# Cross-attention, causal grouped-query self-attention with gating, and top-1 expert feed-forward

A Trainium2 kernel in raw Bass, and a series of changes to it. Each change is traced through the code, then its result is given.

For each of four batches the kernel projects the context, then loops over eight 128-row tiles for cross-attention and the q, k, v projection, and then over the same tiles for causal self-attention, gating, normalisation and router logits. The Tensor engine does transposes and matmuls into PSUM, the Scalar engine exponentials and PSUM copies, the Vector engine elementwise work and reductions, and GpSimd masks, powers and the indirect gather. After all 32 tiles the Vector engine computes each token's expert and sorted place, a loop over `MT` sorted tiles runs the expert matmuls, and a last loop adds the gathered results to the saved base rows. Named semaphores count tiles between engines, `Own.link` makes the Vector engine wait for its own earlier instruction, and DMA semaphores count 16 per transfer. The last two expert blocks of `W1` hold `q_hat` and `y0` until all self-attention tiles are done.

## The inputs

The reference program's inputs, by name, type and shape:

~~~text
x: float32 [4, 1024, 256]
ctx_1024: float32 [4, 154, 256]
L0_xattn_Wq: float32 [256, 256]
L0_xattn_bq: float32 [256]
L0_xattn_Wk: float32 [256, 256]
L0_xattn_bk: float32 [256]
L0_xattn_Wv: float32 [256, 256]
L0_xattn_bv: float32 [256]
L0_xattn_Wo: float32 [256, 256]
L0_xattn_bo: float32 [256]
L0_ffn_ln1_w: float32 [256]
L0_ffn_ln2_w: float32 [256]
L0_ffn_Wq: float32 [256, 256]
L0_ffn_bq: float32 [256]
L0_ffn_Wk: float32 [256, 64]
L0_ffn_bk: float32 [64]
L0_ffn_Wv: float32 [256, 64]
L0_ffn_bv: float32 [64]
L0_ffn_qn_w: float32 [16]
L0_ffn_kn_w: float32 [16]
L0_ffn_Wg: float32 [16, 16]
L0_ffn_bg: float32 [16]
L0_ffn_Wo: float32 [256, 256]
L0_ffn_bo: float32 [256]
L0_ffn_Wr: float32 [256, 8]
L0_ffn_br: float32 [8]
L0_ffn_W1: float32 [8, 256, 1024]
L0_ffn_b1: float32 [8, 1024]
L0_ffn_W2: float32 [8, 512, 256]
L0_ffn_b2: float32 [8, 256]
~~~

## The kernel

This version passes the check below. Parts that the changes do not touch are left out, as marked.

~~~python
import numpy as np
import concourse.bass as bass
from concourse import mybir
from contextlib import ExitStack
fp32 = mybir.dt.float32
bf16 = mybir.dt.bfloat16
i32 = mybir.dt.int32
u32 = mybir.dt.uint32
ALU = mybir.AluOpType
ACT = mybir.ActivationFunctionType
AX = mybir.AxisListType
P = 128
B, S, D = 4, 1024, 256
C = 154
CR = C - P
KR = 32
H, HD = 16, 16
KV = 4
HQ = H // KV
ST = S // P
T = B * ST
NE, HID = 8, 512
MT = T + NE - 1
PARTS = 6
RS = PARTS * HD
QKV = D + 2 * KV * HD
NH2 = H + KV
EPS_LN, EPS_RMS = 1e-5, 1e-6
SCALE = HD ** -0.5
Q_SLOTS = ((0, 3), (3, 5), (5, 6))
K_SLOTS = ((0, 3, 5), (1, 4), (2,))
def build(nc, a, out):
    ctx = ExitStack()
    with ctx:
        def sb(name, shape, dt=fp32):
            return ctx.enter_context(nc.sbuf_tensor(name, shape, dt))
        def ps(name, shape, dt=fp32):
            return ctx.enter_context(nc.psum_tensor(name, shape, dt))
        def sem(name):
            return ctx.enter_context(nc.semaphore(name))
        h2_dram = nc.dram_tensor("h2_rows", (T, P, D), fp32, kind="Internal").ap()
        base_dram = nc.dram_tensor("base_rows", (T, P, D), fp32, kind="Internal").ap()
        xs_dram = nc.dram_tensor("sorted_rows", (MT * P, D), fp32, kind="Internal").ap()
        ys_dram = nc.dram_tensor("sorted_results", (MT * P, D), fp32, kind="Internal").ap()
# ... lines 45 to 60 left out
        rope_s = sb("rope_s", [P, ST, HD])
        W1 = sb("W1", [P, NE, 2, 2 * HID])
        W2 = sb("W2", [P, NE, HID // P, D])
        b1_parts = sb("b1_parts", [P, 2 * HID], bf16)
        b2_parts = sb("b2_parts", [P, D], bf16)
        pick = sb("pick", [P, NE, P], bf16)
        bshift = sb("bshift", [P, 1])
        upper = sb("upper", [P, P])
# ... lines 69 to 72 left out
        ctxT = sb("ctxT", [P, 2, C])
        Kx = sb("Kx", [P, H, P + KR], bf16)
        Vx = sb("Vx", [P, H, 32])
        Vr = sb("Vr", [P, H // 4, P])
# ... lines 77 to 83 left out
        rest = sb("rest", [P, D])
        q_tok = sb("q_tok", [P, H, RS], bf16)
        Qst = sb("Qst", [P, H, P], bf16)
        mx = sb("mx", [P, H])
        nmx = sb("nmx", [P, 2, H], bf16)
        E = [sb(f"E{i}", [P, 1024]) for i in range(3)]
        oT = sb("oT", [P, 512])
        rsum = sb("rsum", [P, H])
        on = sb("on", [P, D])
        onT = sb("onT", [P, 2, P])
        y0_q = W1[:, NE - 2:].rearrange("p e k n -> p (e k n)")
        y0 = W1[:, NE - 1].rearrange("p k (j n) -> p (k j) n", n=D)
        hh = sb("hh", [P, D])
        sq = sb("sq", [P, NH2 * HD])
        ss = sb("ss", [P, 1])
        qkv = sb("qkv", [P, QKV])
        hs = sb("hs", [P, NH2])
        h_rs = sb("h_rs", [P, NH2])
        safe = sb("safe", [P, NH2])
        minus_half = sb("minus_half", [P, NH2])
# ... lines 104 to 107 left out
        rb = sb("rb", [P, NH2 * HD])
        q_hat = W1[:, NE - 2].rearrange("p k (j n) -> p (k j) n", n=D)
        ks_tok = sb("ks_tok", [P, KV, RS + 1], bf16)
        qs_tok = sb("qs_tok", [P, H, RS + 1], bf16)
        Kst = sb("Kst", [P, KV, S], bf16)
        Va = sb("Va", [P, ST, KV, 32])
        gt = sb("gt", [P, 2 * P])
        x2 = sb("x2", [P, D])
        base = sb("base", [P, D])
        h2 = sb("h2", [P, D])
        logits = sb("logits", [P, T, NE])
        ps_u = [ps(f"ps_u{i}", [P, 1024]) for i in range(3)]
        ps_o = ps("ps_o", [P, 512])
        ps_z = ps("ps_z", [P, 512])
        onehot = sb("onehot", [P, T, NE])
        ev_ = sb("ev_", [P, T, NE])
# ... lines 124 to 133 left out
        expert = sb("expert", [P, MT], i32)
        rows, got, fin = ([xb[:, n + i] for i in range(2)] for n in (0, 2, 4))
        xr, yr = xb[:, 6], xb[:, 7]
        names = {}
        def ev(name):
            if name not in names:
                names[name] = sem(name)
            return names[name]
        s_w = sem("s_w")
        s_big = sem("s_big")
        s_ctx = sem("s_ctx")
        s_x = sem("s_x")
        s_st = sem("s_st")
        s_zero = sem("s_zero")
        s_ld = [sem(f"s_ld{i}") for i in range(2)]
        s_sc = [sem(f"s_sc{i}") for i in range(2)]
        s_xr = sem("s_xr")
        s_yr = sem("s_yr")
        s_bl = [sem(f"s_bl{i}") for i in range(2)]
        s_gt = [sem(f"s_gt{i}") for i in range(2)]
        s_out = [sem(f"s_out{i}") for i in range(2)]
        STAGE = 1 if "dbg_h2" in a else 9
        which_f = y0_q[RS:P, 0:H * (P + KR)]
        pick_f = y0_q[:, 3072:3072 + NE * P]
        small = [
            (identf[:], a["identf"]),
            (upper[:], a["upper"]), (ones[:], a["ones"]),
            (count_e[:], a["count_e"].to_broadcast([P, NE])),
            (tile_row[:], a["tile_row"].to_broadcast([P, MT])),
            (w_qkv[:], a["w_qkv"].rearrange("(k p) n -> p k n", p=P)),
            (w_o[:], a["L0_ffn_Wo"].rearrange("(k p) n -> p k n", p=P)),
            (w_gate[:], a["w_gate"]), (b_gate[:], a["b_gate"]),
            (w_r[:], a["L0_ffn_Wr"].rearrange("(k p) n -> p k n", p=P)),
            (b_qkv[:], a["b_qkv"].to_broadcast([P, QKV])),
            (b_o[:], a["bo"].to_broadcast([P, D])),
            (b_r[:], a["br"].to_broadcast([P, NE])),
            (ln1[:], a["ln1"].to_broadcast([P, D])),
            (ln2[:], a["ln2"].to_broadcast([P, D])),
            (qk_w[:].rearrange("p h d -> p (h d)"), a["qk_w"].to_broadcast([P, NH2 * HD])),
            (rope_c[:], a["rope_c"].rearrange("(j p) d -> p j d", p=P)),
            (rope_s[:], a["rope_s"].rearrange("(j p) d -> p j d", p=P)),
            (which_f, a["which_head"]),
            (pick_f, a["pick"]),
            (E[0][:], a["b1_rows"]),
            (E[1][:, 0:D], a["b2_rows"]),
        ]
        for n in range(4):
            small.append((xw[:, n], a["xw"][n].rearrange("(k p) n -> p k n", p=P)))
            small.append((xbias[:, n, :], a["xb"][n:n + 1, :].to_broadcast([P, D])))
        NW = len(small)
        N_CLEARED = 14
        N_CTX, N_X, N_SELF = 12, 22, ST * 7
        class Own:
            def __init__(self, eng, sem_, base):
                self.eng, self.sem, self.n, self.base = eng, sem_, 0, base
            def link(self, ins):
                ins.then_inc(self.sem, 1)
                self.n += 1
                self.eng.wait_ge(self.sem, self.base + self.n)
        s_alone = sem("s_alone")
        def alone(eng):
            eng.sem_inc(s_alone, 1)
        block = ctx.enter_context(nc.Block())
        @block.sync
        def _(sp):
# ... lines 199 to 202 left out
            for e in range(NE - 2):
                sp.dma_start(W1[:, e], a["L0_ffn_W1"][e].rearrange("(k p) n -> p k n", p=P)).then_inc(s_big, 16)
            for e in range(NE):
                sp.dma_start(W2[:, e], a["L0_ffn_W2"][e].rearrange("(k p) n -> p k n", p=P)).then_inc(s_big, 16)
# ... lines 207 to 211 left out
            for b in range(B):
# ... lines 213 to 215 left out
                    sp.wait_ge(ev("base"), b * ST)
                    sp.dma_start(xb[:], a["x"][b * S:(b + 1) * S].rearrange("(j p) n -> p j n", p=P)).then_inc(s_x, 16)
                with sp.Fori(b * ST, (b + 1) * ST) as t:
                    sp.wait_ge(ev("base"), t + 1)
                    sp.dma_start(base_dram[bass.ds(t, 1)].rearrange("a p n -> p (a n)"), base[:]).then_inc(s_st, 16)
                    sp.wait_ge(ev("h2"), t + 1)
                    sp.dma_start(h2_dram[bass.ds(t, 1)].rearrange("a p n -> p (a n)"), h2[:]).then_inc(s_st, 16)
            if STAGE == 1:
                sp.wait_ge(s_st, 32 * (T + 1))
                sp.wait_ge(ev("logits"), T)
                sp.dma_start(a["dbg_h2"], h2_dram).then_inc(s_out[0], 16)
                sp.dma_start(a["dbg_base"], base_dram).then_inc(s_out[0], 16)
                sp.dma_start(a["dbg_log"], logits[:]).then_inc(s_out[0], 16)
                sp.wait_ge(s_out[0], 48)
                return
            sp.wait_ge(ev("x2"), T)
            for e in range(NE - 2, NE):
                sp.dma_start(W1[:, e], a["L0_ffn_W1"][e].rearrange("(k p) n -> p k n", p=P)).then_inc(s_big, 16)
            for t in range(T):
                if t >= 2:
                    sp.wait_ge(s_sc[t % 2], 16 * (t // 2))
                if t == 0:
                    sp.wait_ge(s_st, 32 * (T + 1))
                sp.dma_start(rows[t % 2], h2_dram[t]).then_inc(s_ld[t % 2], 16)
            for i in range(2):
                sp.wait_ge(s_sc[i], 16 * (T // 2))
            with sp.Fori(0, MT) as m:
                sp.wait_ge(ev("rowsT_ps"), m + 1)
                sp.dma_start(xr, xs_dram[bass.ds(m * P, P)]).then_inc(s_xr, 16)
                sp.wait_ge(ev("y_rows"), m + 1)
                sp.dma_start(ys_dram[bass.ds(m * P, P)], yr).then_inc(s_yr, 16)
            for t in range(T):
                if t >= 2:
                    sp.wait_ge(ev("summed"), t - 1)
                sp.dma_start(rows[t % 2], base_dram[t]).then_inc(s_bl[t % 2], 16)
                if t >= 1:
                    sp.wait_ge(ev("summed"), t)
                    sp.dma_start(out[(t - 1) * P:t * P], fin[(t - 1) % 2]).then_inc(s_out[(t - 1) % 2], 16)
            sp.wait_ge(ev("summed"), T)
            sp.dma_start(out[(T - 1) * P:T * P], fin[(T - 1) % 2]).then_inc(s_out[(T - 1) % 2], 16)
            for i in range(2):
                sp.wait_ge(s_out[i], 16 * (T // 2))
        @block.gpsimd
        def _(pool):
            pool.memset(zero_rows[:], 0.0).then_inc(ev("zeros"), 1)
            n = 0
            for dst in (Vx[:], Vr[:], Va[:], Kx[0:RS, :, P:P + KR], b1_parts[:], b2_parts[:]):
                pool.memset(dst, 0.0).then_inc(ev("cleared"), 1)
                n += 1
                pool.wait_ge(ev("cleared"), n)
            pool.memset(minus_half[:], -0.5).then_inc(ev("cleared"), 1)
            n += 1
            for dst in (Vx[:, :, HD:HD + 1], Va[:, :, :, HD:HD + 1], ks_tok[:, :, RS:RS + 1],
                        *(Vr[32 * q:32 * q + CR, :, 32 * q + HD:32 * q + HD + 1] for q in range(4))):
                pool.memset(dst, 1.0).then_inc(ev("cleared"), 1)
# ... lines 271 to 273 left out
            def root(ready, n, k, dst, src, eps, done):
                w = dst.shape[1]
                pool.wait_ge(ev(ready), n)
                alone(pool)
                pool.tensor_scalar(safe[:, 0:w], src, eps, None, ALU.add).then_inc(ev("safe"), 1)
                pool.wait_ge(ev("safe"), k + 1)
                pool.tensor_tensor(dst, safe[:, 0:w], minus_half[:, 0:w], ALU.pow).then_inc(ev(done), 1)
            with pool.Fori(0, B) as b:
# ... lines 282 to 287 left out
                for j in range(ST):
                    for half in range(2):
                        u = j * (j + 1) + 2 * j + half
                        pool.wait_ge(ev("u_probs"), b * (ST * (ST + 1)) + u + 1)
                        alone(pool)
                        e3 = E[u % 3][:].rearrange("p (h n) -> p h n", n=P)
                        pool.affine_select(out=e3, in_=e3, compare_op=ALU.is_ge, fill=0.0, base=0,
# ... lines 295 to 305 left out
            for t in range(T):
                if t >= 2:
                    pool.wait_ge(ev("summed"), t - 1)
                pool.indirect_dma_start(out=got[t % 2], out_offset=None, in_=ys_dram,
                                        in_offset=bass.IndirectOffsetOnAxis(ap=place[:, t:t + 1], axis=0)).then_inc(s_gt[t % 2], 16)
        @block.tensor
        def _(pe):
            pe.sem_inc(ev("rowsT_ps"), 1)
            def ctx_tiles(b):
                pe.wait_ge(s_ctx, b * 16 + 16)
                for w, o in ((1, 0), (2, 256)):
                    for k in range(2):
                        mm = pe.matmul(ps_u[0][:, o:o + D], ctxT[:, k, 0:P], xw[:, w, k], start=(k == 0), stop=(k == 1), skip_group_check=True)
                for k in range(2):
                    pe.matmul(ps_u[0][0:CR, 512:512 + D], ctxT[:, k, P:C], xw[:, 1, k], start=(k == 0), stop=(k == 1))
                for q in range(4):
                    for k in range(2):
                        mm = pe.matmul(ps_u[1][32 * q:32 * q + CR, 0:D], ctxT[:, k, P:C], xw[:, 2, k],
                                       start=(k == 0), stop=(k == 1))
                mm.then_inc(ev("ctx_proj"), 1)
                for n, rows in ((0, P), (1, CR)):
                    pe.wait_ge(ev("k_split"), b * 2 + n + 1)
                    alone(pe)
                    ub = ps_u[2][:].bitcast(bf16)
                    for h in range(H):
                        mm = pe.transpose(ub[0:RS, h * P:h * P + rows], q_tok[0:rows, h, :], identb[0:rows, 0:rows])
                    mm.then_inc(ev("k_turned"), 1)
            def cross_tile(t):
                pe.wait_ge(ev("xn"), t + 1)
                for k in range(2):
                    mm = pe.transpose(ps_z[:, k * P:(k + 1) * P], xn[:, k * P:(k + 1) * P], identf[:])
                mm.then_inc(ev("xnT_ps"), 1)
                pe.wait_ge(ev("xnT"), t + 1)
                for k in range(2):
                    mm = pe.matmul(ps_z[:, 256:512], xnT[:, k], xw[:, 0, k], start=(k == 0), stop=(k == 1))
                mm.then_inc(ev("q_ps"), 1)
                pe.wait_ge(ev("q_split"), t + 1)
                ub = ps_u[0][:].bitcast(bf16)
                for h in range(H):
                    mm = pe.transpose(ub[0:RS, h * P:(h + 1) * P], q_tok[:, h, :], identb[:])
                mm.then_inc(ev("q_turned"), 1)
                pe.wait_ge(ev("q_stack"), t + 1)
                for h in range(H):
                    c, r = h // 3, h % 3
                    dst = ps_u[(c // 2 + 1) % 3][:, (c % 2) * 512 + r * C:(c % 2) * 512 + r * C + C]
                    mm = pe.matmul(dst, Qst[0:RS, h], Kx[0:RS, h, 0:C], start=True, stop=True, skip_group_check=True)
                    if r == 2 or h == H - 1:
                        mm.then_inc(ev("s_rows"), 1)
                pe.wait_ge(ev("shift"), t + 1)
                pe.transpose(ps_z[:].bitcast(bf16)[RS:P, 0:P], nmx[:].rearrange("p a h -> p (a h)"), identb[:], tile_position=(0, RS)).then_inc(ev("shiftT_ps"), 1)
                pe.wait_ge(ev("shiftT"), t + 1)
                for h in range(H):
                    mm = pe.matmul(ps_u[h // 8][:, (h % 8) * P:(h % 8 + 1) * P], Kx[:, h, 0:P], Qst[:, h], start=True, stop=True, skip_group_check=True)
                    if h % 8 == 7:
                        mm.then_inc(ev("s_keys"), 1)
                for h in range(H):
                    q, g = h % 4, h // 4
                    mm = pe.matmul(ps_u[2][32 * q:32 * q + 32, g * P:(g + 1) * P], Kx[:, h, P:P + KR], Qst[:, h],
                                   start=True, stop=True, skip_group_check=True)
                mm.then_inc(ev("s_keys"), 1)
                for h in range(H):
                    q, g = h % 4, h // 4
                    if h % 8 == 0:
                        pe.wait_ge(ev("probs"), t * 3 + h // 8 + 1)
                    pe.matmul(ps_o[32 * q:32 * q + 32, g * P:(g + 1) * P], Vx[:, h], E[h // 8][:, (h % 8) * P:(h % 8 + 1) * P],
                              start=(g == 0), stop=False, skip_group_check=True)
                pe.wait_ge(ev("probs"), t * 3 + 3)
                for g in range(4):
                    mm = pe.matmul(ps_o[:, g * P:(g + 1) * P], Vr[:, g], E[2][:, g * P:(g + 1) * P], start=False, stop=True, skip_group_check=True)
                mm.then_inc(ev("oT_ps"), 1)
                pe.wait_ge(ev("oT"), t + 1)
                for g in range(4):
                    mm = pe.transpose(ps_o[:, g * P:(g + 1) * P], oT[:, g * P:(g + 1) * P], identf[:])
                mm.then_inc(ev("o_ps"), 1)
                pe.wait_ge(ev("on"), t + 1)
                for k in range(2):
                    mm = pe.transpose(ps_z[:, k * P:(k + 1) * P], on[:, k * P:(k + 1) * P], identf[:])
                mm.then_inc(ev("onT_ps"), 1)
                pe.wait_ge(ev("onT"), t + 1)
                for k in range(2):
                    mm = pe.matmul(ps_z[:, 256:512], onT[:, k], xw[:, 3, k], start=(k == 0), stop=(k == 1))
                mm.then_inc(ev("xo_ps"), 1)
            def qkv_tile(t, j):
                pe.wait_ge(ev("hh"), t + 1)
                for k in range(2):
                    mm = pe.transpose(ps_z[:, k * P:(k + 1) * P], hh[:, k * P:(k + 1) * P], identf[:])
                mm.then_inc(ev("hT_ps"), 1)
                pe.wait_ge(ev("hT"), t + 1)
                for k in range(2):
                    mm = pe.matmul(ps_o[:, 0:QKV], xnT[:, k], w_qkv[:, k], start=(k == 0), stop=(k == 1))
                mm.then_inc(ev("qkv_ps"), 1)
                pe.wait_ge(ev("ks_split"), t + 1)
                zb = ps_z[:].bitcast(bf16)
                for g in range(KV):
                    mm = pe.transpose(zb[0:RS + 1, g * P:(g + 1) * P], ks_tok[:, g, :], identb[:])
                mm.then_inc(ev("ks_turned"), 1)
# ... lines 402 to 408 left out
            def units(b, j):
# ... lines 410 to 412 left out
                def scores(u):
# ... lines 414 to 416 left out
                    for g in (2 * half, 2 * half + 1):
                        mm = pe.matmul(ps_u[(base + u) % 3][:, (g % 2) * 512:(g % 2) * 512 + 512],
                                       Kst[0:RS + 1, g, i * P:(i + 1) * P], Qst[0:RS + 1, HQ * g:HQ * g + HQ].rearrange("p h n -> p (h n)"),
                                       start=True, stop=True)
                    mm.then_inc(ev("u_scores"), 1)
# ... lines 422 to 437 left out
            def tail_self(t):
                pe.wait_ge(ev("so_T"), t + 1)
                for g in range(4):
                    mm = pe.transpose(ps_o[:, g * P:(g + 1) * P], oT[:, g * P:(g + 1) * P], identf[:])
                mm.then_inc(ev("so_ps"), 1)
                pe.wait_ge(ev("so_n"), t + 1)
                for k in range(2):
                    mm = pe.transpose(ps_z[:, k * P:(k + 1) * P], on[:, k * P:(k + 1) * P], identf[:])
                mm.then_inc(ev("soT_ps"), 1)
                pe.wait_ge(ev("soT"), t + 1)
                pe.matmul(ps_z[:, 256:512], w_gate[:], onT[:].rearrange("p k n -> p (k n)"), start=True, stop=True).then_inc(ev("gate_ps"), 1)
                pe.wait_ge(ev("gated"), t + 1)
                for k in range(2):
                    mm = pe.matmul(ps_z[:, 0:256], gt[:, k * P:(k + 1) * P], w_o[:, k], start=(k == 0), stop=(k == 1))
                mm.then_inc(ev("wo_ps"), 1)
                pe.wait_ge(ev("h2"), t + 1)
                for k in range(2):
                    mm = pe.transpose(ps_z[:, 256 + k * P:256 + (k + 1) * P], h2[:, k * P:(k + 1) * P], identf[:])
                mm.then_inc(ev("h2T_ps"), 1)
                pe.wait_ge(ev("h2T"), t + 1)
                for k in range(2):
                    mm = pe.matmul(ps_z[:, 0:NE], xnT[:, k], w_r[:, k], start=(k == 0), stop=(k == 1))
                mm.then_inc(ev("logit_ps"), 1)
            pe.wait_ge(s_w, NW * 16)
            with pe.Fori(0, B) as b:
                ctx_tiles(b)
                pe.wait_ge(ev("k_ready"), b * 2 + 2)
                alone(pe)
                with pe.Fori(0, ST) as j:
                    cross_tile(b * ST + j)
                    qkv_tile(b * ST + j, j)
                pe.wait_ge(ev("ks_stack"), b * ST + ST)
                for j in range(ST):
                    prep_self(b, j)
                    units(b, j)
                    tail_self(b * ST + j)
            if STAGE == 1:
# ... lines 475 to 481 left out
            with pe.Fori(0, MT) as m:
                alone(pe)
                e = pe.value_load(expert[0:1, bass.ds(m, 1)], min_val=0, max_val=NE - 1)
                pe.wait_ge(s_xr, 16 * m + 16)
                for k in range(2):
                    mm = pe.transpose(ps_z[:, k * P:(k + 1) * P], xr[:, k * P:(k + 1) * P], identf[:])
                mm.then_inc(ev("rowsT_ps"), 1)
                pe.wait_ge(ev("rowsT"), m + 1)
                for half in (1, 0):
                    dst = ps_u[0][:, half * HID:(half + 1) * HID]
                    for k in range(2):
                        w = W1[:, bass.ds(e, 1), k, half * HID:(half + 1) * HID].rearrange("p a n -> p (a n)")
                        pe.matmul(dst, xnT[:, k], w, start=(k == 0), stop=False)
                    mm = pe.matmul(dst, pick[:, bass.ds(e, 1), :].rearrange("p a n -> p (a n)"), b1_parts[:, half * HID:(half + 1) * HID], start=False, stop=True)
                    mm.then_inc(ev("u_ps"), 1)
                pe.wait_ge(ev("act"), m + 1)
                for k in range(4):
                    mm = pe.transpose(ps_o[:, k * P:(k + 1) * P], E[2][:, k * P:(k + 1) * P], identf[:])
                mm.then_inc(ev("actT_ps"), 1)
                pe.wait_ge(ev("actT"), m + 1)
                for k in range(4):
                    w = W2[:, bass.ds(e, 1), k].rearrange("p a n -> p (a n)")
                    pe.matmul(ps_u[1][:, 0:D], E[1][:, k * P:(k + 1) * P], w, start=(k == 0), stop=False)
                pe.matmul(ps_u[1][:, 0:D], pick[:, bass.ds(e, 1), :].rearrange("p a n -> p (a n)"), b2_parts[:], start=False, stop=True).then_inc(ev("y_ps"), 1)
        @block.scalar
        def _(act):
            def copy(dst, src, name):
                act.activation(dst, src, ACT.Copy).then_inc(ev(name), 1)
            def cross_tile(t):
                act.wait_ge(ev("xnT_ps"), t + 1)
                copy(xnT[:].rearrange("p k n -> p (k n)"), ps_z[:, 0:256], "xnT")
                for u in range(3):
                    act.wait_ge(ev("s_keys"), t * 3 + u + 1)
                    n = 1024 if u < 2 else 512
                    act.activation(E[u][:, 0:n], ps_u[u][:, 0:n], ACT.Exp).then_inc(ev("probs"), 1)
                act.wait_ge(ev("oT_ps"), t + 1)
                copy(oT[:], ps_o[:], "oT")
                act.wait_ge(ev("onT_ps"), t + 1)
                copy(onT[:].rearrange("p k n -> p (k n)"), ps_z[:, 0:256], "onT")
            def qkv_tile(t, y):
                act.wait_ge(ev("y0"), t + 1)
                act.activation(sq[:, 0:D], y, ACT.Square, scale=D ** -0.5, accum_out=ss[:]).then_inc(ev("y0_ss"), 1)
                act.wait_ge(ev("hT_ps"), t + 1)
                copy(xnT[:].rearrange("p k n -> p (k n)"), ps_z[:, 0:256], "hT")
# ... lines 526 to 535 left out
            def tail_self(t):
                act.wait_ge(ev("soT_ps"), t + 1)
                copy(onT[:].rearrange("p k n -> p (k n)"), ps_z[:, 0:256], "soT")
                act.wait_ge(ev("gate_ps"), t + 1)
                act.activation(gt[:], ps_z[:, 256:512], ACT.Exp, bias=nb_gate[:], scale=-1.0).then_inc(ev("gate_exp"), 1)
                act.wait_ge(ev("x2"), t + 1)
                act.activation(sq[:, 0:D], x2[:], ACT.Square, scale=D ** -0.5, accum_out=ss[:]).then_inc(ev("x2_ss"), 1)
# ... lines 543 to 561 left out
        def _(dve):
# ... lines 563 to 578 left out
            Q = dict(hi=(slice(0, 3),), mid=(slice(3, 5),), lo=(slice(5, 6),))
            K = dict(hi=(slice(0, 4, 3), slice(5, 6)), mid=(slice(1, 5, 3),), lo=(slice(2, 3),))
            def ctx_tiles(b):
                own = Own(dve, ev("d_ctx"), b * N_CTX)
                dve.wait_ge(ev("ctx_proj"), b + 1)
                v3 = lambda ap: ap.rearrange("p (h d) -> p h d", d=HD)
                own.link(tt(Vx[:, :, 0:HD], v3(ps_u[0][:, 256:512]), v3(xbias[:, 2]), ALU.add))
                for q in range(4):
                    r = slice(32 * q, 32 * q + CR)
                    vr = Vr[r, :, 32 * q:32 * q + HD]
                    own.link(tt(vr, v3(ps_u[1][r, 0:D])[:, q:H:4], v3(xbias[r, 2])[:, q:H:4], ALU.add)) if q == 3 else \
                        tt(vr, v3(ps_u[1][r, 0:D])[:, q:H:4], v3(xbias[r, 2])[:, q:H:4], ALU.add)
                for n, (rows, col, at) in enumerate(((P, 0, 0), (CR, 512, P))):
                    own.link(tt(qf[0:rows], ps_u[0][0:rows, col:col + D], xbias[0:rows, 1], ALU.add))
                    parts(own, q_tok, rows, H, qf[0:rows], 1.0, done="k_split", **K)
                    dve.wait_ge(ev("k_turned"), b * 2 + n + 1)
                    ub = ps_u[2][:].bitcast(bf16).rearrange("p (h n) -> p h n", n=P)
                    i = dve.tensor_copy(Kx[0:RS, :, at:at + rows], ub[0:RS, :, 0:rows])
                    i.then_inc(ev("k_ready"), 1)
                assert own.n == N_CTX, own.n
# ... lines 599 to 605 left out
            def cross_tile(own, t, j):
                row = lambda buf: buf[:, bass.ds(j, 1), :].rearrange("p a n -> p (a n)")
                norm(own, row(xb), xn[:], 2 * t + 1).then_inc(ev("xn"), 1)
                dve.wait_ge(ev("q_ps"), t + 1)
                own.link(tt(qf[:], ps_z[:, 256:512], xbias[:, 0], ALU.add))
                parts(own, q_tok, P, H, qf[:], SCALE, done="q_split", **Q)
                dve.wait_ge(ev("q_turned"), t + 1)
                ub = ps_u[0][:].bitcast(bf16)
                dve.tensor_copy(Qst[0:RS].rearrange("p h n -> p (h n)"), ub[0:RS, :]).then_inc(ev("q_stack"), 1)
                for c in range(6):
                    n = 3 if c < 5 else 1
                    dve.wait_ge(ev("s_rows"), t * 6 + c + 1)
                    src = ps_u[(c // 2 + 1) % 3][:, (c % 2) * 512:(c % 2) * 512 + n * C].rearrange("p (h n) -> p h n", n=C)
                    i = dve.tensor_reduce(out=mx[:, 3 * c:3 * c + n], in_=src, axis=AX.X, op=ALU.max)
                own.link(i)
                own.link(ts(nmx[:, 0], mx[:], -1.0, None, ALU.mult))
                stt(nmx[:, 1], mx[:], -1.0, nmx[:, 0], ALU.mult, ALU.subtract).then_inc(ev("shift"), 1)
                dve.wait_ge(ev("shiftT_ps"), t + 1)
                own.link(dve.tensor_copy(nmT[RS:P, 0, :], ps_z[:].bitcast(bf16)[RS:P, 0:P]))
                dve.tensor_copy(Qst[RS:P], nmT[RS:P].to_broadcast([P - RS, H, P])).then_inc(ev("shiftT"), 1)
                normalise(own, "o_ps", "on", t)
                dve.wait_ge(ev("xo_ps"), t + 1)
                own.link(tt(row(xb), row(xb), ps_z[:, 256:512], ALU.add))
                own.link(tt(row(xb), row(xb), xbias[:, 3], ALU.add))
                norm(own, row(xb), row(y0), 2 * t + 2).then_inc(ev("y0"), 1)
# ... lines 631 to 643 left out
            def qkv_tile(own, t, j):
                row = lambda buf: buf[:, bass.ds(j, 1), :].rearrange("p a n -> p (a n)")
                dve.wait_ge(ev("y0_rs"), t + 1)
                stt(hh[:], row(y0), rs_row[:], ln1[:], ALU.mult, ALU.mult).then_inc(ev("hh"), 1)
                dve.wait_ge(ev("qkv_ps"), t + 1)
                own.link(tt(qkv[:], ps_o[:, 0:QKV], b_qkv[:], ALU.add))
                dve.tensor_copy(Va[:, bass.ds(j, 1), :, 0:HD].rearrange("p a g d -> p (a g) d"), qkv[:, NH2 * HD:].rearrange("p (g d) -> p g d", d=HD))
                n = NH2 * HD
                own.link(stt(sq[:, 0:n], qkv[:, 0:n], 1.0 / HD, qkv[:, 0:n], ALU.mult, ALU.mult))
                dve.tensor_reduce(out=hs[:], in_=sq[:, 0:n].rearrange("p (h d) -> p h d", d=HD), axis=AX.X, op=ALU.add).then_inc(ev("h_ms"), 1)
                h3 = lambda buf: buf[:, 0:n].rearrange("p (h d) -> p h d", d=HD)
                cb = rope_c[:, bass.ds(j, 1), :].to_broadcast([P, NH2, HD])
                tt(h3(ra), h3(qkv), cb, ALU.mult)
                for half in range(2):
                    o, f = half * (HD // 2), (1 - half) * (HD // 2)
                    sn = rope_s[:, bass.ds(j, 1), o:o + HD // 2].to_broadcast([P, NH2, HD // 2])
                    i = tt(h3(rb)[:, :, o:o + HD // 2], h3(qkv)[:, :, f:f + HD // 2], sn, ALU.mult)
                own.link(i)
                own.link(tt(ra[:], ra[:], rb[:], ALU.add))
                dve.wait_ge(ev("h_rs"), t + 1)
                own.link(tt(h3(ra), h3(ra), h_rs[:].rearrange("p (h d) -> p h d", d=1).to_broadcast([P, NH2, HD]), ALU.mult))
                own.link(tt(ra[:, D:n], ra[:, D:n], qk_w[:].rearrange("p h d -> p (h d)")[:, D:n], ALU.mult))
                tt(row(q_hat), ra[:, 0:D], qk_w[:].rearrange("p h d -> p (h d)")[:, 0:D], ALU.mult)
                parts(own, ks_tok, P, KV, ra[:, D:n], 1.0, done="ks_split", **K)
                dve.wait_ge(ev("ks_turned"), t + 1)
                dve.tensor_copy(Kst[0:RS + 1, :, bass.ds(j * P, P)],
                                ps_z[:].bitcast(bf16)[0:RS + 1, 0:KV * P].rearrange("p (g n) -> p g n", n=P)).then_inc(ev("ks_stack"), 1)
            def prep_self(own, b, j):
                parts(own, qs_tok, P, H, q_hat[:, j], SCALE, done="qs_split", **Q)
                dve.wait_ge(ev("qs_turned"), b * ST + j + 1)
                dve.tensor_copy(Qst[0:RS + 1].rearrange("p h n -> p (h n)"), ps_u[0][:].bitcast(bf16)[0:RS + 1, :]).then_inc(ev("qs_stack"), 1)
            def tail_self(own, b, j):
                t = b * ST + j
                normalise(own, "so_ps", "so_n", t)
                dve.wait_ge(ev("gate_exp"), t + 1)
                own.link(ts(gt[:], gt[:], 1.0, None, ALU.add))
                own.link(dve.reciprocal(gt[:], gt[:]))
                tt(gt[:], gt[:], onT[:].rearrange("p k n -> p (k n)"), ALU.mult).then_inc(ev("gated"), 1)
                dve.wait_ge(ev("wo_ps"), t + 1)
                own.link(tt(x2[:], y0[:, j], ps_z[:, 0:256], ALU.add))
                tt(x2[:], x2[:], b_o[:], ALU.add).then_inc(ev("x2"), 1)
                dve.wait_ge(ev("x2"), t + 1)
                dve.wait_ge(s_st, 32 * t + 32)
                tt(base[:], x2[:], xb[:, j], ALU.add).then_inc(ev("base"), 1)
                dve.wait_ge(ev("x2_rs"), t + 1)
                stt(h2[:], x2[:], rs_row[:], ln2[:], ALU.mult, ALU.mult).then_inc(ev("h2"), 1)
                dve.wait_ge(ev("logit_ps"), t + 1)
                tt(logits[:, bass.ds(t, 1), :].rearrange("p a e -> p (a e)"), ps_z[:, 0:NE], b_r[:], ALU.add).then_inc(ev("logits"), 1)
            dve.wait_ge(s_w, NW * 16)
            dve.wait_ge(ev("cleared"), N_CLEARED)
            own = Own(dve, ev("d_first"), 0)
            dve.tensor_copy(identb[:], identf[:])
            dve.tensor_copy(pick[:].rearrange("p e n -> p (e n)"), pick_f)
            own.link(dve.tensor_copy(Kx[RS:P].rearrange("p h n -> p (h n)"), which_f))
            own.link(ts(nb_gate[:], b_gate[:], -1.0, None, ALU.mult))
            own.link(tt(ra[:, 0:HD], qk_w[:, 0], qk_w[:, H], ALU.mult))
            own.link(dve.tensor_reduce(out=bshift[:], in_=ra[:, 0:HD], axis=AX.X, op=ALU.max, apply_absolute_value=True))
            own.link(ts(bshift[:], bshift[:], -SCALE * HD, None, ALU.mult))
            own.link(dve.tensor_copy(qs_tok[:, :, RS:RS + 1], bshift[:].rearrange("p (a b) -> p a b", a=1).to_broadcast([P, H, 1])))
            for src, dst, n in ((E[0], b1_parts, 2 * HID), (E[1], b2_parts, D)):
                tb = E[2][:].bitcast(bf16)
                for r in (0, 32, 64):
                    g = slice(r, r + NE)
# ... lines 707 to 710 left out
            with dve.Fori(0, B) as b:
                dve.wait_ge(s_x, b * 16 + 16)
                ctx_tiles(b)
                with dve.Fori(0, ST) as j:
                    own = Own(dve, ev("d_x"), (b * ST + j) * N_X)
                    cross_tile(own, b * ST + j, j)
                    qkv_tile(own, b * ST + j, j)
                    assert own.n == N_X, own.n
                own = Own(dve, ev("d_self"), b * N_SELF)
                for j in range(ST):
                    prep_self(own, b, j)
                    tail_self(own, b, j)
                assert own.n == N_SELF, own.n
            if STAGE == 1:
                return
            own = Own(dve, ev("d_route"), 0)
            te = lambda ap: ap.rearrange("p (t e) -> p t e", e=1).to_broadcast([P, T, NE])
            dve.wait_ge(ev("logits"), T)
            own.link(dve.tensor_reduce(out=best[:], in_=logits[:], axis=AX.X, op=ALU.max))
            own.link(tt(ev_[:], logits[:], te(best[:]), ALU.is_ge))
            own.link(tt(ev_[:], ev_[:], count_e[:].rearrange("p (a e) -> p a e", a=1).to_broadcast([P, T, NE]), ALU.mult))
            own.link(dve.tensor_reduce(out=best[:], in_=ev_[:], axis=AX.X, op=ALU.max))
            tt(onehot[:], ev_[:], te(best[:]), ALU.is_equal).then_inc(ev("onehot"), 1)
            dve.wait_ge(ev("ranks"), 1)
            own.link(dve.tensor_copy(total[:], ps_u[0][:, 512:512 + T * NE].rearrange("p (t e) -> p e t", e=NE)))
            for e in range(NE):
                i = dve.tensor_tensor_scan(cum[:, e], ones[:, 0:T], total[:, e], 0.0, ALU.mult, ALU.add)
            own.link(i)
            own.link(ts(padded[:], cum[:, :, T - 1], float(P - 1), None, ALU.add))
            own.link(dve.tensor_copy(whole[:], padded[:]))
            own.link(ts(whole[:], whole[:], ((1 << 24) - 1) // P * P, None, ALU.bitwise_and))
            own.link(dve.tensor_copy(padded[:], whole[:]))
            own.link(dve.tensor_tensor_scan(offset[:], ones[:, 0:NE], padded[:], 0.0, ALU.mult, ALU.add))
            own.link(tt(offset[:], offset[:], padded[:], ALU.subtract))
            own.link(tt(cum[:], cum[:], total[:], ALU.subtract))
            own.link(tt(cum[:], cum[:], offset[:].rearrange("p (e t) -> p e t", t=1).to_broadcast([P, NE, T]), ALU.add))
            own.link(tt(ev_[:], ps_u[0][:, 0:T * NE].rearrange("p (t e) -> p t e", e=NE), cum[:].rearrange("p e t -> p t e"), ALU.add))
            own.link(tt(ev_[:], ev_[:], onehot[:], ALU.mult))
            own.link(dve.tensor_reduce(out=placef[:], in_=ev_[:], axis=AX.X, op=ALU.add))
            own.link(dve.tensor_copy(place[:], placef[:]))
            own.link(tt(owns[:], tile_row[:].rearrange("p (m e) -> p m e", e=1).to_broadcast([P, MT, NE]),
                        offset[:].rearrange("p (m e) -> p m e", m=1).to_broadcast([P, MT, NE]), ALU.is_ge))
            own.link(dve.tensor_reduce(out=expertf[:], in_=owns[:], axis=AX.X, op=ALU.add))
            own.link(ts(expertf[:], expertf[:], -1.0, None, ALU.add))
            dve.tensor_copy(expert[:], expertf[:]).then_inc(ev("places"), 1)
            with dve.Fori(0, MT) as m:
                dve.wait_ge(ev("u_ps"), 2 * m + 2)
                dve.wait_ge(ev("sig"), m + 1)
                tt(E[2][:, 0:HID], ps_u[0][:, 0:HID], E[0][:, 0:HID], ALU.mult).then_inc(ev("act"), 1)
                dve.wait_ge(ev("y_ps"), m + 1)
                dve.wait_ge(s_yr, 16 * m + 16)
                dve.tensor_copy(yr, ps_u[1][:, 0:D]).then_inc(ev("y_rows"), 1)
            for t in range(T):
                dve.wait_ge(s_bl[t % 2], 16 * (t // 2 + 1))
                dve.wait_ge(s_gt[t % 2], 16 * (t // 2 + 1))
                if t >= 2:
                    dve.wait_ge(s_out[t % 2], 16 * (t // 2))
                tt(fin[t % 2], got[t % 2], rows[t % 2], ALU.add).then_inc(ev("summed"), 1)
def rope_tables():
    inv = (np.float32(1.0) / np.float32(10000.0) ** (np.arange(0, HD, 2, dtype=np.float32) / np.float32(HD))).astype(np.float32)
    f = (np.arange(S, dtype=np.float32)[:, None] * inv[None, :]).astype(np.float32)
    c, s = np.cos(f.astype(np.float64)).astype(np.float32), np.sin(f.astype(np.float64)).astype(np.float32)
    return np.concatenate([c, c], 1), np.concatenate([-s, s], 1)
def layout(inputs):
    g = {k: np.asarray(v) for k, v in inputs.items()}
    f, x = "L0_ffn_", "L0_xattn_"
    r = {"x": g["x"].reshape(B * S, D), "ctxT": np.ascontiguousarray(g["ctx_1024"].transpose(0, 2, 1))}
    r["xw"] = np.stack([g[x + n].T for n in ("Wq", "Wk", "Wv", "Wo")])
    r["xb"] = np.stack([g[x + n] for n in ("bq", "bk", "bv", "bo")])
    r["w_qkv"] = np.concatenate([g[f + "Wq"], g[f + "Wk"], g[f + "Wv"]], 1)
    r["b_qkv"] = np.concatenate([g[f + "bq"], g[f + "bk"], g[f + "bv"]])[None]
    r["qk_w"] = np.concatenate([np.tile(g[f + "qn_w"], H), np.tile(g[f + "kn_w"], KV)])[None]
    for n, k in (("bo", "bo"), ("br", "br"), ("ln1", "ln1_w"), ("ln2", "ln2_w")):
        r[n] = g[f + k][None]
    for n in ("Wo", "Wr", "W1", "W2"):
        r[f + n] = g[f + n]
    w = np.zeros((P, P), g[f + "Wg"].dtype)
    for i in range(P // HD):
        w[i * HD:(i + 1) * HD, i * HD:(i + 1) * HD] = g[f + "Wg"]
    r["w_gate"] = w
    r["b_gate"] = np.tile(g[f + "bg"], P // HD)[:, None]
    for n, k in (("b1_rows", "b1"), ("b2_rows", "b2")):
        v = np.zeros((P, g[f + k].shape[1]), g[f + k].dtype)
        for s in range(3):
            v[32 * s:32 * s + NE] = g[f + k]
        r[n] = v
    r["identf"] = np.eye(P, dtype=np.float32)
    r["upper"], r["ones"] = np.triu(np.ones((P, P), np.float32), 1), np.ones((P, P), np.float32)
    r["count_e"] = (NE - np.arange(NE, dtype=np.float32))[None]
    r["tile_row"] = (P * np.arange(MT, dtype=np.float32))[None]
    r["rope_c"], r["rope_s"] = rope_tables()
    pick = np.zeros((P, NE, P), np.float32)
    which = np.zeros((2 * H, H, P + KR), np.float32)
    for s in range(3):
        for e in range(NE):
            pick[32 * s + e, e] = 1
    for s in range(2):
        for h in range(H):
            which[s * H + h, h, 0:C] = 1
    r["pick"], r["which_head"] = pick.reshape(P, -1), which.reshape(2 * H, -1)
    return {k: np.ascontiguousarray(v) for k, v in r.items()}
def kernel(**inputs):
    import concourse.bacc as bacc
    from concourse.bass_utils import run_bass_kernel_spmd
    nc = bacc.Bacc("TRN2", target_bir_lowering=False, num_devices=1)
    arrays = layout(inputs)
    aps = {n: nc.dram_tensor(f"in_{n}", v.shape, mybir.dt.from_np(v.dtype), kind="ExternalInput").ap() for n, v in arrays.items()}
    out = nc.dram_tensor("out", (B * S, D), fp32, kind="ExternalOutput").ap()
    build(nc, aps, out)
    r = run_bass_kernel_spmd(nc, [{f"in_{n}": v for n, v in arrays.items()}], core_ids=[0])
    return r.results[0]["out"].reshape(B, S, D)
~~~

## The check

Each version is built for the chip and then run in the instruction-level simulator with its race detector on. The run must end, and the outputs must be finite and agree with the reference within bounds. A version can fail by a data race (a PSUM bank conflict among them), a semaphore race, a deadlock, NaN or inf, wrong values, a read of memory that it has not written, or a refusal by the build. The simulator fills memory that was never written with NaN and refuses most reads of bytes that still belong to an earlier tile.

## Change 1, to the kernel above

~~~diff
--- before.py
+++ after.py
@@ -91,7 +91,6 @@
         rsum = sb("rsum", [P, H])
         on = sb("on", [P, D])
         onT = sb("onT", [P, 2, P])
-        y0_q = W1[:, NE - 2:].rearrange("p e k n -> p (e k n)")
         y0 = W1[:, NE - 1].rearrange("p k (j n) -> p (k j) n", n=D)
         hh = sb("hh", [P, D])
         sq = sb("sq", [P, NH2 * HD])
@@ -151,12 +150,10 @@
         s_yr = sem("s_yr")
         s_bl = [sem(f"s_bl{i}") for i in range(2)]
         s_gt = [sem(f"s_gt{i}") for i in range(2)]
-        s_out = [sem(f"s_out{i}") for i in range(2)]
+        s_out = sem("s_out")
         STAGE = 1 if "dbg_h2" in a else 9
-        which_f = y0_q[RS:P, 0:H * (P + KR)]
-        pick_f = y0_q[:, 3072:3072 + NE * P]
         small = [
-            (identf[:], a["identf"]),
+            (identf[:], a["identf"]), (identb[:], a["identb"]),
             (upper[:], a["upper"]), (ones[:], a["ones"]),
             (count_e[:], a["count_e"].to_broadcast([P, NE])),
             (tile_row[:], a["tile_row"].to_broadcast([P, MT])),
@@ -172,8 +169,8 @@
             (qk_w[:].rearrange("p h d -> p (h d)"), a["qk_w"].to_broadcast([P, NH2 * HD])),
             (rope_c[:], a["rope_c"].rearrange("(j p) d -> p j d", p=P)),
             (rope_s[:], a["rope_s"].rearrange("(j p) d -> p j d", p=P)),
-            (which_f, a["which_head"]),
-            (pick_f, a["pick"]),
+            (pick[:], a["pick"]),
+            (Kx[RS:P, :, :], a["which_head"]),
             (E[0][:], a["b1_rows"]),
             (E[1][:, 0:D], a["b2_rows"]),
         ]
@@ -223,10 +220,10 @@
             if STAGE == 1:
                 sp.wait_ge(s_st, 32 * (T + 1))
                 sp.wait_ge(ev("logits"), T)
-                sp.dma_start(a["dbg_h2"], h2_dram).then_inc(s_out[0], 16)
-                sp.dma_start(a["dbg_base"], base_dram).then_inc(s_out[0], 16)
-                sp.dma_start(a["dbg_log"], logits[:]).then_inc(s_out[0], 16)
-                sp.wait_ge(s_out[0], 48)
+                sp.dma_start(a["dbg_h2"], h2_dram).then_inc(s_out, 16)
+                sp.dma_start(a["dbg_base"], base_dram).then_inc(s_out, 16)
+                sp.dma_start(a["dbg_log"], logits[:]).then_inc(s_out, 16)
+                sp.wait_ge(s_out, 48)
                 return
             sp.wait_ge(ev("x2"), T)
             for e in range(NE - 2, NE):
@@ -250,11 +247,10 @@
                 sp.dma_start(rows[t % 2], base_dram[t]).then_inc(s_bl[t % 2], 16)
                 if t >= 1:
                     sp.wait_ge(ev("summed"), t)
-                    sp.dma_start(out[(t - 1) * P:t * P], fin[(t - 1) % 2]).then_inc(s_out[(t - 1) % 2], 16)
+                    sp.dma_start(out[(t - 1) * P:t * P], fin[(t - 1) % 2]).then_inc(s_out, 16)
             sp.wait_ge(ev("summed"), T)
-            sp.dma_start(out[(T - 1) * P:T * P], fin[(T - 1) % 2]).then_inc(s_out[(T - 1) % 2], 16)
-            for i in range(2):
-                sp.wait_ge(s_out[i], 16 * (T // 2))
+            sp.dma_start(out[(T - 1) * P:T * P], fin[(T - 1) % 2]).then_inc(s_out, 16)
+            sp.wait_ge(s_out, 16 * T)
         @block.gpsimd
         def _(pool):
             pool.memset(zero_rows[:], 0.0).then_inc(ev("zeros"), 1)
@@ -462,7 +458,6 @@
             with pe.Fori(0, B) as b:
                 ctx_tiles(b)
                 pe.wait_ge(ev("k_ready"), b * 2 + 2)
-                alone(pe)
                 with pe.Fori(0, ST) as j:
                     cross_tile(b * ST + j)
                     qkv_tile(b * ST + j, j)
@@ -692,9 +687,6 @@
             dve.wait_ge(s_w, NW * 16)
             dve.wait_ge(ev("cleared"), N_CLEARED)
             own = Own(dve, ev("d_first"), 0)
-            dve.tensor_copy(identb[:], identf[:])
-            dve.tensor_copy(pick[:].rearrange("p e n -> p (e n)"), pick_f)
-            own.link(dve.tensor_copy(Kx[RS:P].rearrange("p h n -> p (h n)"), which_f))
             own.link(ts(nb_gate[:], b_gate[:], -1.0, None, ALU.mult))
             own.link(tt(ra[:, 0:HD], qk_w[:, 0], qk_w[:, H], ALU.mult))
             own.link(dve.tensor_reduce(out=bshift[:], in_=ra[:, 0:HD], axis=AX.X, op=ALU.max, apply_absolute_value=True))
@@ -764,7 +756,7 @@
                 dve.wait_ge(s_bl[t % 2], 16 * (t // 2 + 1))
                 dve.wait_ge(s_gt[t % 2], 16 * (t // 2 + 1))
                 if t >= 2:
-                    dve.wait_ge(s_out[t % 2], 16 * (t // 2))
+                    dve.wait_ge(s_out, 16 * (t - 1))
                 tt(fin[t % 2], got[t % 2], rows[t % 2], ALU.add).then_inc(ev("summed"), 1)
 def rope_tables():
     inv = (np.float32(1.0) / np.float32(10000.0) ** (np.arange(0, HD, 2, dtype=np.float32) / np.float32(HD))).astype(np.float32)
@@ -772,6 +764,7 @@
     c, s = np.cos(f.astype(np.float64)).astype(np.float32), np.sin(f.astype(np.float64)).astype(np.float32)
     return np.concatenate([c, c], 1), np.concatenate([-s, s], 1)
 def layout(inputs):
+    import ml_dtypes
     g = {k: np.asarray(v) for k, v in inputs.items()}
     f, x = "L0_ffn_", "L0_xattn_"
     r = {"x": g["x"].reshape(B * S, D), "ctxT": np.ascontiguousarray(g["ctx_1024"].transpose(0, 2, 1))}
@@ -794,7 +787,8 @@
         for s in range(3):
             v[32 * s:32 * s + NE] = g[f + k]
         r[n] = v
-    r["identf"] = np.eye(P, dtype=np.float32)
+    bf = ml_dtypes.bfloat16
+    r["identf"], r["identb"] = np.eye(P, dtype=np.float32), np.eye(P, dtype=np.float32).astype(bf)
     r["upper"], r["ones"] = np.triu(np.ones((P, P), np.float32), 1), np.ones((P, P), np.float32)
     r["count_e"] = (NE - np.arange(NE, dtype=np.float32))[None]
     r["tile_row"] = (P * np.arange(MT, dtype=np.float32))[None]
@@ -807,7 +801,7 @@
     for s in range(2):
         for h in range(H):
             which[s * H + h, h, 0:C] = 1
-    r["pick"], r["which_head"] = pick.reshape(P, -1), which.reshape(2 * H, -1)
+    r["pick"], r["which_head"] = pick.astype(bf), which.astype(bf)
     return {k: np.ascontiguousarray(v) for k, v in r.items()}
 def kernel(**inputs):
     import concourse.bacc as bacc
~~~

The change loads `identb`, `pick` and `Kx[RS:P]` as bf16 inputs, merges the two `s_out` semaphores into one, and drops `alone(pe)` before the inner loop. Two things are to be checked: whether `s_out` reaching `16 * (t - 1)` means the earlier store from `fin[t % 2]` has fully landed, and whether the `s_w` wait covers every first read of the loaded constants.

Trip `t` of the Vector engine writes `fin[t % 2]`, which store `t - 2` reads. Stores 0 to `t - 2` add exactly `16 * (t - 1)` to `s_out`, but store `t - 1` can be in flight too, so the count alone may mix the two. The same trip waits for `s_bl[t % 2]`, on which only load `t` is pending. The Sync queue issues load `t` after store `t - 2`; both span 128 rows, hence 16 engines. The Trainium skill ("DMA: Bandwidth & Descriptors") says an engine's semaphore increment lands only after its earlier writes. Load `t`'s full count therefore comes after store `t - 2`. The closing `16 * T` counts all 32 stores.

`NW = len(small)` is 23 + 8 = 31, a wait for 496. `pe.wait_ge(s_w, NW * 16)` precedes `with pe.Fori(0, B) as b:`, and the tensor reads of `identb`, `pick` and `Kx` follow it. `Kx[RS:P]` is partitions 96 to 127, apart from the writes into `Kx[0:RS`. `alone(pe)` holds no wait, and no printed line waits on `s_alone`, so its removal relaxes no order.

Verdict: it passes the check.

Result: the version passed the check.

## Change 2, to the kernel above

~~~diff
--- before.py
+++ after.py
@@ -725,7 +725,6 @@
                 return
             own = Own(dve, ev("d_route"), 0)
             te = lambda ap: ap.rearrange("p (t e) -> p t e", e=1).to_broadcast([P, T, NE])
-            dve.wait_ge(ev("logits"), T)
             own.link(dve.tensor_reduce(out=best[:], in_=logits[:], axis=AX.X, op=ALU.max))
             own.link(tt(ev_[:], logits[:], te(best[:]), ALU.is_ge))
             own.link(tt(ev_[:], ev_[:], count_e[:].rearrange("p (a e) -> p a e", a=1).to_broadcast([P, T, NE]), ALU.mult))
~~~

The change removes the Vector engine's wait for `ev("logits")` to reach `T` before the routing phase. Two things are to be checked: whether another wait still completes the last tile's write into `logits` before the first `tensor_reduce` reads it, and whether the writes of all earlier tiles are covered by waits that follow them in the Vector stream.

The add into `logits` is the last Vector instruction of `tail_self`, and it carries `then_inc(ev("logits"), 1)`. The wait in front of it, `dve.wait_ge(ev("logit_ps"), t + 1)`, concerns the matmul that feeds it. After tile 31 come `Own(dve, ev("d_route"), 0)` and the `te` lambda, which are Python only, and then the `tensor_reduce` over all of `logits[:]`. The wait that `own.link` adds stands behind that reduce and counts `d_route`. The reduce is therefore issued with tile 31's add still open. The Trainium skill ("VectorE: DVE Perf Modes") states that the drain between operations does not make a same-engine read after write safe; a semaphore or an intervening operation does.

For tiles 0 to 30, the next `tail_self` runs `own.link(ts(gt[:], gt[:], 1.0, None, ALU.add))`, whose wait needs a later instruction of the in-order Vector queue to complete. Those 31 writes are covered. Tile 31's eight columns are read unsynchronised: a data race on `logits`, and a real hazard on the chip.

Verdict: it fails with a data race.

Result: the version failed with a data race.

~~~text
RaceCondition: Single-core race (core 0)
READ(logits) without proper synchronization with prior op WRITE(logits) which is DVE instruction #2086, but this READ is only synchronized with DVE instructions through #2085.
Prior Instruction I-3541 : DVE TensorTensor out=[dt.float32@logits_set:R[DVE_tmp_3546][[256, 128], [1, 8]]] in=[dt.float32@ps_z_set:[[512, 128], [1, 8]], dt.float32@b_r_set:[[8, 128], [1, 8]]] op=AluOpType.add  update:S[logits]++1
Current Instruction I-3550 : DVE TensorReduce out=[dt.float32@best_set:[[32, 128], [1, 32]]] in=[dt.float32@logits_set:[[256, 128], [8, 32], [1, 8]]] op=AluOpType.max axis=AxisListType.X  update:S[d_route]++1
~~~

## Change 3, to the kernel above

~~~diff
--- before.py
+++ after.py
@@ -91,7 +91,6 @@
         rsum = sb("rsum", [P, H])
         on = sb("on", [P, D])
         onT = sb("onT", [P, 2, P])
-        y0_q = W1[:, NE - 2:].rearrange("p e k n -> p (e k n)")
         y0 = W1[:, NE - 1].rearrange("p k (j n) -> p (k j) n", n=D)
         hh = sb("hh", [P, D])
         sq = sb("sq", [P, NH2 * HD])
@@ -153,10 +152,8 @@
         s_gt = [sem(f"s_gt{i}") for i in range(2)]
         s_out = [sem(f"s_out{i}") for i in range(2)]
         STAGE = 1 if "dbg_h2" in a else 9
-        which_f = y0_q[RS:P, 0:H * (P + KR)]
-        pick_f = y0_q[:, 3072:3072 + NE * P]
         small = [
-            (identf[:], a["identf"]),
+            (identf[:], a["identf"]), (identb[:], a["identb"]),
             (upper[:], a["upper"]), (ones[:], a["ones"]),
             (count_e[:], a["count_e"].to_broadcast([P, NE])),
             (tile_row[:], a["tile_row"].to_broadcast([P, MT])),
@@ -172,8 +169,8 @@
             (qk_w[:].rearrange("p h d -> p (h d)"), a["qk_w"].to_broadcast([P, NH2 * HD])),
             (rope_c[:], a["rope_c"].rearrange("(j p) d -> p j d", p=P)),
             (rope_s[:], a["rope_s"].rearrange("(j p) d -> p j d", p=P)),
-            (which_f, a["which_head"]),
-            (pick_f, a["pick"]),
+            (pick[:], a["pick"]),
+            (Kx[RS:P, :, :], a["which_head"]),
             (E[0][:], a["b1_rows"]),
             (E[1][:, 0:D], a["b2_rows"]),
         ]
@@ -452,7 +449,7 @@
                 mm.then_inc(ev("wo_ps"), 1)
                 pe.wait_ge(ev("h2"), t + 1)
                 for k in range(2):
-                    mm = pe.transpose(ps_z[:, 256 + k * P:256 + (k + 1) * P], h2[:, k * P:(k + 1) * P], identf[:])
+                    mm = pe.transpose(ps_z[:, 256 + k * P:256 + (k + 1) * P], hh[:, k * P:(k + 1) * P], identf[:])
                 mm.then_inc(ev("h2T_ps"), 1)
                 pe.wait_ge(ev("h2T"), t + 1)
                 for k in range(2):
@@ -692,9 +689,6 @@
             dve.wait_ge(s_w, NW * 16)
             dve.wait_ge(ev("cleared"), N_CLEARED)
             own = Own(dve, ev("d_first"), 0)
-            dve.tensor_copy(identb[:], identf[:])
-            dve.tensor_copy(pick[:].rearrange("p e n -> p (e n)"), pick_f)
-            own.link(dve.tensor_copy(Kx[RS:P].rearrange("p h n -> p (h n)"), which_f))
             own.link(ts(nb_gate[:], b_gate[:], -1.0, None, ALU.mult))
             own.link(tt(ra[:, 0:HD], qk_w[:, 0], qk_w[:, H], ALU.mult))
             own.link(dve.tensor_reduce(out=bshift[:], in_=ra[:, 0:HD], axis=AX.X, op=ALU.max, apply_absolute_value=True))
@@ -772,6 +766,7 @@
     c, s = np.cos(f.astype(np.float64)).astype(np.float32), np.sin(f.astype(np.float64)).astype(np.float32)
     return np.concatenate([c, c], 1), np.concatenate([-s, s], 1)
 def layout(inputs):
+    import ml_dtypes
     g = {k: np.asarray(v) for k, v in inputs.items()}
     f, x = "L0_ffn_", "L0_xattn_"
     r = {"x": g["x"].reshape(B * S, D), "ctxT": np.ascontiguousarray(g["ctx_1024"].transpose(0, 2, 1))}
@@ -794,7 +789,8 @@
         for s in range(3):
             v[32 * s:32 * s + NE] = g[f + k]
         r[n] = v
-    r["identf"] = np.eye(P, dtype=np.float32)
+    bf = ml_dtypes.bfloat16
+    r["identf"], r["identb"] = np.eye(P, dtype=np.float32), np.eye(P, dtype=np.float32).astype(bf)
     r["upper"], r["ones"] = np.triu(np.ones((P, P), np.float32), 1), np.ones((P, P), np.float32)
     r["count_e"] = (NE - np.arange(NE, dtype=np.float32))[None]
     r["tile_row"] = (P * np.arange(MT, dtype=np.float32))[None]
@@ -807,7 +803,7 @@
     for s in range(2):
         for h in range(H):
             which[s * H + h, h, 0:C] = 1
-    r["pick"], r["which_head"] = pick.reshape(P, -1), which.reshape(2 * H, -1)
+    r["pick"], r["which_head"] = pick.astype(bf), which.astype(bf)
     return {k: np.ascontiguousarray(v) for k, v in r.items()}
 def kernel(**inputs):
     import concourse.bacc as bacc
~~~

The change loads `identb`, `pick` and `Kx[RS:P]` directly as bf16 inputs, and makes the router transpose in `tail_self` read `hh` instead of `h2`. Two things are to be checked: whether `hh` holds tile `t`'s `ln2`-normalised rows when that transpose reads it, and whether the `s_w` wait covers every first read of the loaded constants.

`qkv_tile` writes `hh` with `stt(hh[:], row(y0), rs_row[:], ln1[:], ALU.mult, ALU.mult)`, and the inner `Fori(0, ST)` runs it for all eight tiles before the first `tail_self` of that batch. During `tail_self`, `hh` thus holds the `ln1`-normalised rows of `j` = 7, taken before self-attention. The `ln2` rows of tile `t` go to `h2`; the transpose still waits for `ev("h2")` but reads `hh`. All eight tiles of a batch therefore feed the same 128 rows to the router, and `logits` holds their scores eight times.

`onehot`, `place` and `expert` derive from `logits`, while the token rows are loaded from `h2_dram`. A token in tiles 0 to 6 of a batch gets the expert that scores best for the `hh` row of a different token, so `W1[:, bass.ds(e, 1)` selects the wrong weights wherever that is not its own best expert.

`NW = len(small)` is 31, and `pe.wait_ge(s_w, NW * 16)` stands before every tensor read of `identb`, `pick` and `Kx`. Nothing races and the numbers stay finite; the output is wrong through routing.

Verdict: it gives wrong values.

Result: the version gave wrong values.

~~~text
output 0 (4, 1024, 256): relative error 3.359e-01 (under 2e-2 is asked for); farthest at (2, 751, 167): 0.032729387283325195 for -4.099742889404297
~~~

## Change 4, to the kernel above

~~~diff
--- before.py
+++ after.py
@@ -153,10 +153,8 @@
         s_gt = [sem(f"s_gt{i}") for i in range(2)]
         s_out = [sem(f"s_out{i}") for i in range(2)]
         STAGE = 1 if "dbg_h2" in a else 9
-        which_f = y0_q[RS:P, 0:H * (P + KR)]
-        pick_f = y0_q[:, 3072:3072 + NE * P]
         small = [
-            (identf[:], a["identf"]),
+            (identf[:], a["identf"]), (identb[:], a["identb"]),
             (upper[:], a["upper"]), (ones[:], a["ones"]),
             (count_e[:], a["count_e"].to_broadcast([P, NE])),
             (tile_row[:], a["tile_row"].to_broadcast([P, MT])),
@@ -172,8 +170,8 @@
             (qk_w[:].rearrange("p h d -> p (h d)"), a["qk_w"].to_broadcast([P, NH2 * HD])),
             (rope_c[:], a["rope_c"].rearrange("(j p) d -> p j d", p=P)),
             (rope_s[:], a["rope_s"].rearrange("(j p) d -> p j d", p=P)),
-            (which_f, a["which_head"]),
-            (pick_f, a["pick"]),
+            (pick[:], a["pick"]),
+            (Kx[RS:P, :, :], a["which_head"]),
             (E[0][:], a["b1_rows"]),
             (E[1][:, 0:D], a["b2_rows"]),
         ]
@@ -692,9 +690,6 @@
             dve.wait_ge(s_w, NW * 16)
             dve.wait_ge(ev("cleared"), N_CLEARED)
             own = Own(dve, ev("d_first"), 0)
-            dve.tensor_copy(identb[:], identf[:])
-            dve.tensor_copy(pick[:].rearrange("p e n -> p (e n)"), pick_f)
-            own.link(dve.tensor_copy(Kx[RS:P].rearrange("p h n -> p (h n)"), which_f))
             own.link(ts(nb_gate[:], b_gate[:], -1.0, None, ALU.mult))
             own.link(tt(ra[:, 0:HD], qk_w[:, 0], qk_w[:, H], ALU.mult))
             own.link(dve.tensor_reduce(out=bshift[:], in_=ra[:, 0:HD], axis=AX.X, op=ALU.max, apply_absolute_value=True))
@@ -772,6 +767,7 @@
     c, s = np.cos(f.astype(np.float64)).astype(np.float32), np.sin(f.astype(np.float64)).astype(np.float32)
     return np.concatenate([c, c], 1), np.concatenate([-s, s], 1)
 def layout(inputs):
+    import ml_dtypes
     g = {k: np.asarray(v) for k, v in inputs.items()}
     f, x = "L0_ffn_", "L0_xattn_"
     r = {"x": g["x"].reshape(B * S, D), "ctxT": np.ascontiguousarray(g["ctx_1024"].transpose(0, 2, 1))}
@@ -794,7 +790,8 @@
         for s in range(3):
             v[32 * s:32 * s + NE] = g[f + k]
         r[n] = v
-    r["identf"] = np.eye(P, dtype=np.float32)
+    bf = ml_dtypes.bfloat16
+    r["identf"], r["identb"] = np.eye(P, dtype=np.float32), np.eye(P, dtype=np.float32).astype(bf)
     r["upper"], r["ones"] = np.triu(np.ones((P, P), np.float32), 1), np.ones((P, P), np.float32)
     r["count_e"] = (NE - np.arange(NE, dtype=np.float32))[None]
     r["tile_row"] = (P * np.arange(MT, dtype=np.float32))[None]
@@ -807,7 +804,7 @@
     for s in range(2):
         for h in range(H):
             which[s * H + h, h, 0:C] = 1
-    r["pick"], r["which_head"] = pick.reshape(P, -1), which.reshape(2 * H, -1)
+    r["pick"], r["which_head"] = pick.astype(bf), which.astype(bf)
     return {k: np.ascontiguousarray(v) for k, v in r.items()}
 def kernel(**inputs):
     import concourse.bacc as bacc
~~~

The change loads `identb`, `pick` and `Kx[RS:P]` directly as bf16 inputs, replacing the fp32 staging in `y0_q` and three Vector copies. Two things are to be checked: whether the `s_w` wait at `NW * 16` orders these loads before every tensor-engine read of them, and whether the arrays from `layout` match their destinations in shape, dtype and partition range.

`NW = len(small)` counts 23 listed entries and 8 from the loop over `n`, 31 in all, so `wait_ge(s_w, NW * 16)` asks for 496, the full 16 of every entry. On the tensor queue this wait stands directly before `with pe.Fori(0, B) as b:`. `identb` is first read by the transposes of `ctx_tiles`, `Kx[:, h, 0:P]` by the matmuls of `cross_tile`, and `pick` in the loop over `MT`. All three come after the wait.

The `pick` array is (128, 8, 128), as is its tile. `which` is (32, 16, 160); `RS` is 96, so `Kx[RS:P, :, :]` is 32 partitions of 16 by 160. `kernel` declares inputs with `from_np(v.dtype)`, so `.astype(bf)` makes both sources bf16 like their tiles. No cast arises, which the Trainium skill ("DMA: Bandwidth & Descriptors") allows only from GpSimd. Zeros and ones are exact in bf16. The memset of `Kx[0:RS, :, P:P + KR]` and the copies into `Kx[0:RS, :, at:at + rows]` stop at partition 95, so the loaded rows stay intact.

Verdict: it passes the check.

Result: the version passed the check.
